# A change to a kernel

A Trainium2 kernel in Tile. Each change is traced through the code before it is run; then its result is given, and at the end why.

## The inputs

The reference program's inputs, by name, type and shape:

~~~text
x: float32 [3125, 256]
src: int32 [53125]
dst: int32 [53125]
edge_attr_3: float32 [53125, 3]
edge_type_8: int32 [53125]
L0_gnn_Wl1: float32 [256, 256]
L0_gnn_Wr1: float32 [256, 256]
L0_gnn_att1: float32 [4, 64]
L0_gnn_b1: float32 [256]
L0_gnn_Wl2: float32 [256, 256]
L0_gnn_Wr2: float32 [256, 256]
L0_gnn_att2: float32 [1, 256]
L0_gnn_b2: float32 [256]
L0_ffn_W_fx: float32 [256, 512]
L0_ffn_b_fx: float32 [512]
L0_ffn_W_x: float32 [256, 512]
L0_ffn_b_x: float32 [512]
L0_ffn_W_slice: float32 [64, 64]
L0_ffn_b_slice: float32 [64]
L0_ffn_W_q: float32 [64, 64]
L0_ffn_W_k: float32 [64, 64]
L0_ffn_W_v: float32 [64, 64]
L0_ffn_W_out: float32 [512, 256]
L0_ffn_b_out: float32 [256]
L0_ffn_temperature: float32 [1, 8, 1, 1]
L1_gnn_weight: float32 [8, 256, 256]
L1_gnn_h_bias: float32 [256]
L1_gnn_loop_weight: float32 [256, 256]
L1_ffn_W_gat: float32 [256, 16]
L1_ffn_att_src: float32 [4, 4]
L1_ffn_att_dst: float32 [4, 4]
L1_ffn_b_gat: float32 [16]
L1_ffn_ln_gamma: float32 [16]
L1_ffn_ln_beta: float32 [16]
L1_ffn_W1: float32 [4, 256, 512]
L1_ffn_b1: float32 [4, 512]
L1_ffn_W2: float32 [4, 512, 256]
L1_ffn_b2: float32 [4, 256]
L1_ffn_edge_index: int32 [2, 65536]
L2_gnn_W1: float32 [256, 256]
L2_gnn_b1: float32 [256]
L2_gnn_W2: float32 [256, 256]
L2_gnn_b2: float32 [256]
L2_ffn_router_w: float32 [32, 256]
L2_ffn_router_b: float32 [32]
L2_ffn_W1: float32 [32, 256, 64]
L2_ffn_b1: float32 [32, 64]
L2_ffn_W2: float32 [32, 64, 256]
L2_ffn_b2: float32 [32, 256]
L3_gnn_W: float32 [256, 256]
L3_gnn_a_src: float32 [8, 32]
L3_gnn_a_dst: float32 [8, 32]
L3_gnn_edge_W: float32 [256, 3]
L3_gnn_edge_b: float32 [256]
L3_gnn_bias: float32 [256]
L3_ffn_Wg: float32 [256, 8]
L3_ffn_bg: float32 [8]
L3_ffn_W1: float32 [8, 256, 1024]
L3_ffn_b1: float32 [8, 1024]
L3_ffn_W2: float32 [8, 1024, 256]
L3_ffn_b2: float32 [8, 256]
~~~

## The kernel

This version passes the check below. Parts that the changes do not touch are left out, as marked.

~~~python
import itertools
import math
from contextlib import ExitStack
from types import SimpleNamespace
import concourse.bass as bass
import concourse.tile as tile
from concourse import mybir
from concourse._compat import with_exitstack
from concourse.masks import make_identity
F32 = mybir.dt.float32
BF16 = mybir.dt.bfloat16
I32 = mybir.dt.int32
# ... lines 13 to 17 left out
P = 128
D = 256
KD = D // P
N = 3125
NT = (N + P - 1) // P
NP = NT * P
# ... lines 24 to 30 left out
CHUNKS = [(c, min(512, NP - c)) for c in range(0, NP, 512)]
def n_edge_tiles(n_edges):
    return (n_edges + NT * (P - 1)) // P
def parts(tc, a, k, X, XNT):
    nc = tc.nc
    dram, ident, ident_b, lane, ones = k.dram, k.ident, k.ident_b, k.lane, k.ones
# ... lines 37 to 44 left out
    def spread(ap, shape):
        return ap[:, :, None].to_broadcast(shape)
    def root(pool, v, shape, least, name):
        s = pool.tile(shape, F32, name=name + "_s")
        nc.scalar.activation(s, v, AF.Sqrt)
        r = pool.tile(shape, F32, name=name + "_r")
        root_from(s, v, r, least)
        return r
# ... lines 53 to 60 left out
        with tc.tile_pool(name="tp", bufs=4, space=PSUM) as tp:
# ... lines 62 to 70 left out
        with tc.tile_pool(name="ln", bufs=1) as lp:
# ... lines 72 to 110 left out
        nc.vector.tensor_scalar(past, d_i, float(N), None, op0=ALU.is_ge)
# ... lines 112 to 121 left out
        before = sp.tile([P, P], F32, name="before")
# ... lines 123 to 140 left out
        nc.vector.tensor_scalar(pos, w_f, float(NT), DROPPED, op0=ALU.is_ge, op1=ALU.mult)
# ... lines 142 to 151 left out
        nc.gpsimd.iota(tile_no, pattern=[[1, TW]], base=0, channel_multiplier=0,
                       allow_small_or_imprecise_dtypes=True)
# ... lines 154 to 178 left out
        with tc.tile_pool(name=name + "_k", bufs=1) as kp:
# ... lines 180 to 186 left out
        src, dst = a["L1_ffn_edge_index"][0], a["L1_ffn_edge_index"][1]
        with tc.tile_pool(name="route_p", bufs=1) as sp, tc.tile_pool(name="route_w", bufs=2) as sw, \
# ... lines 189 to 211 left out
    def gather(pool, table, width, idx, name="g"):
        g = pool.tile([P, width], F32, name=name)
        gather.last = nc.gpsimd.indirect_dma_start(out=g, out_offset=None, in_=table,
                                                  in_offset=bass.IndirectOffsetOnAxis(ap=idx, axis=0))
        return g
    def one_hot(pool, rec, t):
        oh = pool.tile([P, P], F32, name="oh")
# ... lines 219 to 221 left out
        nc.vector.scalar_tensor_tensor(out_, in_, 0.2, in_, op0=ALU.mult, op1=ALU.max)
    def softmax_edges(T, rec, win, table, width, H, C1, dst_feat, dst_w, logits, M, O, psum,
# ... lines 224 to 226 left out
        with tc.tile_pool(name="eg", bufs=LAG * STEPS + 2) as eg, \
                tc.tile_pool(name="ew", bufs=LAG * STEPS) as ew:
# ... lines 229 to 231 left out
            def steps(t):
# ... lines 233 to 255 left out
                pb = psum.tile([P, H, P], F32, name="pb", bufs=2 if nb == 1 else 1)
# ... lines 257 to 286 left out
                if H == 1:
                    last = nc.vector.scalar_tensor_tensor(ob, ob, ex[:, 1:2], ag, op0=ALU.mult, op1=ALU.add)
# ... lines 289 to 297 left out
    def sum_edges(T, rec, win, table, idx_word, acc, width, count=False):
        with tc.tile_pool(name="sg", bufs=6) as sg, tc.tile_pool(name="sw", bufs=3) as sw, \
# ... lines 300 to 302 left out
            for t in range(T):
# ... lines 304 to 306 left out
                g = gather(sg, table, width, rec_i[:, t, idx_word : idx_word + 1])
                oh = one_hot(sw, rec, t)
                ps = sps.tile([P, width + int(count)], F32, name="sum_ps")
                nc.tensor.matmul(ps[:, :width], oh, g, start=True, stop=True)
                if count:
                    nc.tensor.matmul(ps[:, width : width + 1], oh, ones[:, 0:1], start=True, stop=True)
# ... lines 313 to 348 stand in the diff
        st = pool.tile([E, NP], F32, name=name)
        with tc.tile_pool(name="rt", bufs=2, space=PSUM) as rp:
            for c, n in CHUNKS:
                ps = rp.tile([E, 512], F32, name="rt_ps")
                for i in range(n // P):
                    nc.tensor.transpose(ps[:, i * P : (i + 1) * P], s[:, c // P + i, :], ident)
                nc.vector.tensor_copy(st[:, c : c + n], ps[:, :n])
        return st
    def moe(E, F, gates, w1, b1, w2, b2):
        FC = F // P
        with tc.tile_pool(name="mw", bufs=2) as mw, tc.tile_pool(name="mc", bufs=1) as mc:
            b1_sb = mc.tile([P, E, FC], F32, name="b1_sb")
# ... lines 361 to 364 left out
            with tc.tile_pool(name="mps", bufs=3, space=PSUM) as mps, tc.tile_pool(name="mh", bufs=2) as mh:
# ... lines 366 to 369 left out
                for e in range(E):
# ... lines 371 to 374 left out
                    for c, n in CHUNKS:
                        ht = mh.tile([P, FC, 512], F32, name="ht")
# ... lines 377 to 390 left out
    def gatv2(wl, wr, att, H, rec, win, T, O):
        C = D // H
        table = dram.tile([NP, H * (C + 1)], F32, name=f"gat{H}")
        with tc.tile_pool(name="gp", bufs=1) as gp:
# ... lines 395 to 399 left out
            M = gp.tile([P, NT, H], F32, name="M")
            nc.vector.memset(O[:, :, :, C : C + 1], 1.0)
            att_v = att_r.rearrange("p (h c) -> p h c", h=H)
            def score(m, into):
                nc.vector.tensor_mul(m, m, att_v)
                nc.vector.tensor_reduce(into, m, AX.X, ALU.add)
            with tc.tile_pool(name="gw", bufs=2) as gw, tc.tile_pool(name="gps", bufs=2, space=PSUM) as gps:
# ... lines 407 to 427 left out
        with tc.tile_pool(name="l0", bufs=1) as lp, tc.tile_pool(name="l0w", bufs=2) as lw:
# ... lines 429 to 445 left out
        with tc.tile_pool(name="l0", bufs=1) as lp, tc.tile_pool(name="l0w", bufs=2) as lw:
# ... lines 447 to 455 left out
    def layer_slices():
        H, C, INNER = 8, 64, 512
        PR = H // 2
        with tc.tile_pool(name="sc", bufs=1) as sc, tc.tile_pool(name="sk", bufs=2) as sk:
# ... lines 460 to 527 left out
            at = sc.tile([P, PR, C], F32, name="at")
            vs = sc.tile([P, PR, P], F32, name="vs")
            with tc.tile_pool(name="atp", bufs=1, space=PSUM) as atp:
                for c in range(PR):
                    tb = sk.tile([P, P], F32, name="tb")
# ... lines 533 to 562 left out
                for c in range(PR):
                    tb = sk.tile([P, P], F32, name="tb")
# ... lines 565 to 591 left out
    def layer_rgcn(rec, win, T, deg):
        R = 8
        layernorm()
        table = dram.tile([R * NP, D], F32, name="rel")
        with tc.tile_pool(name="rc", bufs=1) as rc, tc.tile_pool(name="rw", bufs=2) as rw:
# ... lines 597 to 604 left out
            with tc.tile_pool(name="rps", bufs=4, space=PSUM) as rps:
                for t in range(NT):
                    hx = rw.tile([P, R, D], F32, name="hx")
                    for r in range(0, R, 2):
# ... lines 609 to 611 left out
                        if r % 4:
                            nc.scalar.copy(dst_, ps)
# ... lines 614 to 618 left out
                    node_matmul(ps, t, wl, slice(0, D))
                    nc.scalar.copy(acc[:, t, :D], ps)
            sum_edges(T, rec, win, table, 2, acc, D, count=True)
            nc.vector.tensor_scalar_add(deg, acc[:, :, D], 1.0)
            for t in range(NT):
# ... lines 624 to 656 stand in the diff
        WID = H * (C + 1) + H
        layernorm()
        table = dram.tile([NP, WID], F32, name="gmoe")
        with tc.tile_pool(name="gc", bufs=1) as gc:
            wg = kxn(a["L1_ffn_W_gat"], HC, gc, "wg")
            rows = {k: row(a["L1_ffn_" + k], HC, gc, k)
                    for k in ("att_src", "att_dst", "b_gat", "ln_gamma", "ln_beta")}
            S = [P, NT, HC]
            def all_nodes(k):
                return rows[k][:, None, :].to_broadcast(S)
            hg = gc.tile(S, F32, name="hg")
# ... lines 668 to 672 left out
            O = gc.tile([P, NT, H, C + 1], F32, name="O")
            nc.vector.memset(O[:, :, :, C : C + 1], 1.0)
            nc.vector.tensor_copy(O[:, :, :, :C], hg.rearrange("p t (h c) -> p t h c", h=H))
            tb = gc.tile([P, NT, WID], F32, name="tb")
            nc.vector.tensor_copy(tb[:, :, : H * (C + 1)], O.rearrange("p t h c -> p t (h c)"))
            tmp = gc.tile(S, F32, name="tmp")
# ... lines 679 to 684 left out
            M = gc.tile([P, NT, H], F32, name="M")
# ... lines 686 to 694 left out
            gates = gat_gates(gc, O, hg, tmp, rows)
            moe(4, 512, gates, a["L1_ffn_W1"], a["L1_ffn_b1"], a["L1_ffn_W2"], a["L1_ffn_b2"])
    def layer_gcn(rec, win, T, deg):
        with tc.tile_pool(name="nc_", bufs=1) as cp, tc.tile_pool(name="ncw", bufs=2) as cw:
# ... lines 699 to 733 left out
    def layer_switch():
        E, H = 32, 64
        PR = E // 2
        with tc.tile_pool(name="wc", bufs=1) as wc:
# ... lines 738 to 751 left out
            with tc.tile_pool(name="wr", bufs=1) as wr:
# ... lines 753 to 763 left out
            with tc.tile_pool(name="wps", bufs=3, space=PSUM) as wps, tc.tile_pool(name="wh", bufs=2) as wh:
                for c, n in CHUNKS:
                    ht = wh.tile([P, PR, 512], F32, name="hts")
# ... lines 767 to 783 left out
        H, C = 8, 32
# ... lines 785 to 787 left out
        with tc.tile_pool(name="ac", bufs=1) as ac:
# ... lines 789 to 796 left out
            O = ac.tile([P, NT, H, C + 1], F32, name="O")
# ... lines 798 to 843 left out
        E = 8
        with tc.tile_pool(name="fc", bufs=1) as fc:
# ... lines 846 to 858 left out
    with tc.tile_pool(name="gconst", bufs=1) as const:
# ... lines 860 to 881 left out
        with tc.tile_pool(name="rtp", bufs=1) as rtp:
# ... lines 883 to 891 left out
E = 53125
# ... lines 893 to 912 left out
KS = profile()
# ... lines 914 to 916 left out
BATCH = 5
# ... lines 918 to 924 left out
KR = [n - 1 for n in KS]
OFFR = [sum(KR[:g]) for g in range(NT)]
TOTR = sum(KR)
# ... lines 928 to 932 left out
def gather(nc, out_, table, idx):
    return nc.gpsimd.indirect_dma_start(out=out_, out_offset=None, in_=table, in_offset=index(idx))
def scatter(tc, group, table, idx, in_, **bounds):
    s = tc.nc.gpsimd.indirect_dma_start(out=table, out_offset=index(idx), in_=in_, in_offset=None, **bounds)
    tc.declare_no_dep(s.ins, group=group, reason="each node has a row of its own")
    tc.add_to_no_dep_group(group, s.ins)
def pipeline(tc, seq, bufs, lead, fetch, steps, tail, beside=None, pace=2):
    at = SimpleNamespace(fetched=0, step=0, live=0, tails=[])
    n = len(seq)
    def turn():
        for _ in range(2):
            if at.fetched < n and at.live < bufs and at.fetched <= at.step + lead:
                fetch(*seq[at.fetched])
                at.fetched += 1
                at.live += 1
        ended = None
        if at.step < at.fetched or at.fetched == n:
            for j, step in enumerate(steps):
                i = at.step - j
                if 0 <= i < n:
                    done = step(*seq[i])
                    if j == len(steps) - 1:
                        at.live -= done or 0
                        if seq[i][3]:
                            ended = tail(seq[i][0])
            at.step += 1
        for t in list(at.tails):
            done = next(t, None)
            if done is None:
                at.tails.remove(t)
            else:
                at.live -= done
        if ended:
            at.tails.append(ended)
        if beside:
            for _ in range(pace):
                next(beside, None)
# ... lines 970 to 1000 left out
    nc.gpsimd.iota(cls_f, pattern=[[1, DC]], base=0, channel_multiplier=0, allow_small_or_imprecise_dtypes=True)
    before = pool.tile([P, P], F32, name="before")
# ... lines 1003 to 1007 left out
    S = [R, DC, M]
    oh = pool.tile(S, F32, name="oh0")
# ... lines 1010 to 1050 left out
        for _ in range(4):
# ... lines 1052 to 1062 left out
    nc.gpsimd.iota(u, pattern=[[0, RJ // P], [1, P]], base=0, channel_multiplier=0)
# ... lines 1064 to 1066 left out
    nc.vector.tensor_scalar(here, d_i, float(N), None, op0=ALU.is_lt)
# ... lines 1068 to 1094 left out
    nc, dram, ident, ones = tc.nc, k.dram, k.ident, k.ones
# ... lines 1096 to 1100 left out
    with tc.tile_pool(name="pr", bufs=1) as pr, tc.tile_pool(name="prw", bufs=3) as prw, \
# ... lines 1102 to 1112 left out
        nc.gpsimd.iota(n_f, pattern=[[P, NT]], base=0, channel_multiplier=1,
                       allow_small_or_imprecise_dtypes=True)
# ... lines 1115 to 1128 left out
        S = pr.tile([P, NT + 1], F32, name="S")
# ... lines 1130 to 1134 left out
                rows = prw.tile([P, EJ], I32, name="rows", bufs=6)
# ... lines 1136 to 1149 left out
        nc.vector.tensor_scalar(real, n_f, float(N), None, op0=ALU.is_lt)
# ... lines 1151 to 1158 left out
        for _ in by_degree(tc, k, pr, lambda n: prp.tile([P, P], F32, name="s_ps", bufs=2)[:, :n], "perm", cls,
                           NP, KS, (n_f, S[:, :NT], deg), k.perm_d, bad[:, 0:1]):
# ... lines 1161 to 1178 left out
        at = pr.tile([EP, EJ, 3], F32, name="attr")
# ... lines 1180 to 1215 left out
def quick(ctx: ExitStack, tc: tile.TileContext, a: dict, out: bass.AP, k):
    nc, dram, ident, ones = tc.nc, k.dram, k.ident, k.ones
# ... lines 1218 to 1230 left out
    nc.gpsimd.iota(slot, pattern=[[1, KS[0]]], base=0, channel_multiplier=0,
                   allow_small_or_imprecise_dtypes=True)
# ... lines 1233 to 1235 left out
    def pid(g):
        return PRi[:, g, 0:1]
    def table_of(name, width, rows=NP + 1):
# ... lines 1239 to 1244 left out
        ps = psum.tile([P, KD, P], F32, name="tps", bufs=2)
# ... lines 1246 to 1248 left out
    def norm_pieces(pool, psum, gs, into=None, then=()):
# ... lines 1250 to 1252 left out
        var, s_, r = (pool.tile([P, n], F32, name="ln_" + k_) for k_ in ("var", "s", "r"))
# ... lines 1254 to 1275 left out
    def normed(pool, psum, gs, into=None):
        for _ in norm_pieces(pool, psum, gs, into):
# ... lines 1278 to 1282 left out
    def cleared(tin):
        r = tin.shape[0] // P
        for i in range(0, r, 8):
            n = min(8, r - i)
            nc.sync.dma_start(tin[i * P : (i + n) * P, :].rearrange("(r p) d -> p r d", p=P),
                              zeros[:, None, :].to_broadcast([P, n, D]))
            yield 0
    SWE, SWH = 32, 64
    sw_T, sw_in, sw_out = token_tables("sw", 1, SWE, P)
    E3, F3, R3 = 8, 1024, 2 * P
    FC3 = F3 // P
    T3, top_in, top_out = token_tables("top", 2, E3, R3)
    def expert_places(pool, psum, ohs, n_exp, rows, T, pos_i):
        M = NT * len(ohs)
        S = [P, n_exp, M]
        oh = pool.tile(S, F32, name="pl_oh")
# ... lines 1299 to 1303 left out
        before = pool.tile([P, P], F32, name="pl_before")
# ... lines 1305 to 1321 left out
        base = pool.tile([P, n_exp], F32, name="pl_base")
# ... lines 1323 to 1332 left out
        nc.gpsimd.iota(tile_no, pattern=[[1, TW]], base=0, channel_multiplier=0,
                       allow_small_or_imprecise_dtypes=True)
# ... lines 1335 to 1346 left out
    def in_turns(T, steps, beside=None, pace=None):
        with tc.manual_schedule():
            for s in range(T + max(d for _, d in steps)):
                for step, d in steps[::-1]:
                    if 0 <= s - d < T:
                        step(s - d)
                if beside:
                    for _ in range(pace(s)):
                        next(beside, None)
            if beside:
                for _ in beside:
                    pass
    def chunks(g, own=0):
        n = KS[g] + own
        return [(c, min(C4, n - c)) for c in range(0, n, C4)]
    def all_chunks(own=0):
        return [(g, c, n, c + n == KS[g] + own) for g in range(NT) for c, n in chunks(g, own)]
    def weigh(pool, psum, g, L, H, tiles, own=0):
# ... lines 1365 to 1375 left out
        den = pool.tile([P, H], F32, name="den")
# ... lines 1377 to 1405 left out
    def gat(H, table, own_rows, att, gp, mp, sp, psum, opened, finish, beside=None):
        W = D + H
        st = {}
        def fetch(g, c, n, last):
# ... lines 1410 to 1416 left out
        def own(g, c, n, last):
# ... lines 1418 to 1427 left out
        def score(g, c, n, last):
# ... lines 1429 to 1438 left out
    def plain_sum(table, idx, gp, psum, start, tail, beside=None):
        accs, tiles = {}, {}
        def fetch(g, c, n, last):
# ... lines 1442 to 1444 left out
        def add(g, c, n, last):
# ... lines 1446 to 1449 left out
            for s in range(n):
                nc.tensor.matmul(accs[g], ident, t[:, s, :], start=False, stop=(last and s == n - 1))
            return 1
        pipeline(tc, all_chunks(), 12, 8, fetch, (add,), lambda g: tail(g, accs.pop(g)), beside, 4)
    adj = dram.tile([NT, P, NT * P], BF16, name="adj")
    TILES, at = [], 0
    for g in range(NT):
        w = min(10, P // KS[g])
        n = -(-P // w)
        if at % P + n > P:
            at = -(-at // P) * P
        TILES.append((w, n, at))
        at += n
    TB = -(-at // P)
# ... lines 1464 to 1470 stand in the diff
            nc.gpsimd.iota(firsts[:, g, :], pattern=[[w, NJ]], base=w, channel_multiplier=0,
                           allow_small_or_imprecise_dtypes=True)
        j_f = pool.tile([P, 1], F32, name="ep_j")
# ... lines 1474 to 1483 stand in the diff
        pb = pool.tile([P, 2, TOT], F32, name="ep_pb")
        nc.vector.tensor_single_scalar(part, src, P - 1, op=ALU.bitwise_and)
        nc.vector.tensor_copy(pb[:, 0, :], part)
# ... lines 1487 to 1498 stand in the diff
            e = w * KS[g]
            full, rest = P // w, P % w * KS[g]
            rows = slots_of(g).rearrange("(s m) -> s m", s=2)
            r = at % P
            nc.sync.dma_start(W[r : r + full, at // P, :, :e],
                              rows[:, : full * e].rearrange("s (i e) -> i s e", e=e))
            if rest:
                nc.sync.dma_start(W[r + full : r + n, at // P, :, :rest],
                                  rows[:, full * e :].rearrange("s (i e) -> i s e", i=1))
        columns = wp.tile([P, 256], BF16, name="em_c")
# ... lines 1509 to 1553 stand in the diff
    csr_d = dram.tile([RQ * R2W + 48, 1], I32, name="csr_d")
    perm2_d = dram.tile([NP, 4], F32, name="perm2_d")
    def route_lists(pool, psum):
        keys = pool.tile([P, RJ + P], F32, name="rl_k")
# ... lines 1558 to 1565 left out
        at = keys[:, :P].bitcast(mybir.dt.uint32)
# ... lines 1567 to 1572 left out
        base = keys[:, 3 * P : 3 * P + 1]
        nc.gpsimd.iota(base, pattern=[[0, 1]], base=1, channel_multiplier=R1S, allow_small_or_imprecise_dtypes=True)
        nc.vector.tensor_scalar(at_f[:, :RQ], at_f[:, :RQ], base, None, op0=ALU.add)
        yield 0
        ps = psum.tile([P, W1], F32, name="lr", bufs=2)[:RQ, : 2 * P]
# ... lines 1578 to 1583 left out
    def route_pieces(pool):
        pieces = pool.tile([RQ, 2, P], I32, name="rp_at")
        nc.sync.dma_start(pieces, pieces_d)
        G = pool.tile([RQ, P, RC], F32, name="rp_g")
# ... lines 1588 to 1590 left out
    def route_merge(pool, psum, pieces, G):
        Gi = G.bitcast(I32)
        S = [RQ, P, RC]
# ... lines 1594 to 1613 left out
        ps = psum(2)
        nc.tensor.matmul(ps, ones, count, start=True, stop=True)
# ... lines 1616 to 1620 left out
        nc.gpsimd.iota(local, pattern=[[0, 1]], base=2 - 3400 + 24, channel_multiplier=25,
                       allow_small_or_imprecise_dtypes=True)
# ... lines 1623 to 1768 left out
    with tc.tile_pool(name="rt", bufs=1) as rt_pool:
# ... lines 1770 to 1776 left out
        with tc.tile_pool(name="sc", bufs=1) as sc:
# ... lines 1778 to 1899 left out
            with tc.tile_pool(name="sop", bufs=2, space=PSUM) as sop, tc.tile_pool(name="sk", bufs=2) as sk:
# ... lines 1901 to 1915 left out
                def rel_rows(g):
                    hx = sk.tile([P, 8 * D], F32, name="hx")
                    for r in range(0, 8, 2):
                        ps = sop.tile([P, 2 * D], F32, name="hx_ps")
                        f.node_matmul(ps, g, w, slice(r * D, (r + 2) * D))
                        if r % 4:
                            nc.scalar.copy(hx[:, r * D : (r + 2) * D], ps)
                        else:
                            nc.vector.tensor_copy(hx[:, r * D : (r + 2) * D], ps)
                    scatter(tc, "rel", rel_n, pid(g), hx)
# ... lines 1926 to 1928 left out
                    normed(sk, sop, gs)
                    for g in gs:
                        rel_rows(g)
        H, C = 4, 4
# ... lines 1933 to 1938 stand in the diff
            hb = f.row(a["L1_gnn_h_bias"], D, wp, "h_bias")
            wg = f.kxn(a["L1_ffn_W_gat"], HC, wp, "wg")
            at_r = wp.tile([P, 2, HC], F32, name="at_r")
            for i, n in enumerate(("att_src", "att_dst")):
                ap = a["L1_ffn_" + n]
                nc.sync.dma_start(at_r[:, i, :], bass.AP(tensor=ap.tensor, offset=ap.offset, ap=[[0, P], [1, HC]]))
# ... lines 1945 to 1947 left out
            def tail(g, acc):
                nc.vector.scalar_tensor_tensor(X[:, g, :], acc, 0.5 ** 0.5, X[:, g, :], op0=ALU.mult, op1=ALU.add)
                nc.vector.tensor_add(X[:, g, :], X[:, g, :], hb)
                if g % BATCH < BATCH - 1:
                    return
                yield 0
                gs = range(g - BATCH + 1, g + 1)
                yield from norm_pieces(sp, psum, gs)
                tbs = []
                for g_ in gs:
                    ps = psum.tile([P, HC], F32, name="hg_ps", bufs=2)
                    f.node_matmul(ps, g_, wg, slice(0, HC))
# ... lines 1960 to 1965 stand in the diff
                    nc.vector.tensor_reduce(tb[:, H * (C + 1) : H * (C + 3)],
                                            m.rearrange("p s (h c) -> p (s h) c", h=H), AX.X, ALU.add)
                    tbs.append(tb)
                    yield 0
                yield 0
                yield 0
                for g_, tb in zip(gs, tbs):
                    scatter(tc, "gm", gm, pid(g_), tb)
                    yield 0
            merge = route_merge(wp, lambda n: psum.tile([P, P], F32, name="m_ps")[:, :n], pieces, G)
            plain_sum(rel, relz, gp, psum, loop, tail, merge)
            for _ in merge:
                pass
# ... lines 1979 to 1992 stand in the diff
            own[g] = sp.tile([P, GW], F32, name="own", bufs=4)
            gather(nc, own[g], gm, PR2i[:, g, 0:1])
        def fetch(g):
            t = tiles[g] = gp.tile([P, KR[g] + 1, GW], F32, name="gt")
            for i in range(KR[g]):
                gather(nc, t[:, i, :], gm, recs2[:, OFFR[g] + i : OFFR[g] + i + 1])
# ... lines 1999 to 2004 stand in the diff
            nc.vector.tensor_add(L, t[:, :, H * (C + 1) : H * (C + 2)],
                                 own[g][:, None, H * (C + 2) : H * (C + 3)].to_broadcast([P, K + 1, H]))
            f.leaky(L, L)
            nc.vector.tensor_add(L[:, :K, :], L[:, :K, :], pen2[:, :, None].to_broadcast([P, K, H]))
            mx = sp.tile([P, H], F32, name="mx")
            nc.vector.tensor_reduce(mx, L.rearrange("p k h -> p h k"), AX.X, ALU.max)
            nc.vector.tensor_sub(L, L, mx[:, None, :].to_broadcast([P, K + 1, H]))
            nc.scalar.activation(L, L, AF.Exp)
        def add(g):
            K, t, L = KR[g], tiles.pop(g), Ls.pop(g)
            tv = t[:, :, : H * (C + 1)].rearrange("p k (h c) -> p k h c", h=H)
# ... lines 2016 to 2028 stand in the diff
        tb = gc.tile([P, NT, GW], F32, name="tbn")
        nc.sync.dma_start(tb, gm.rearrange("(t p) w -> p t w", p=P))
        O = gc.tile([P, NT, H, C + 1], F32, name="O")
        nc.vector.tensor_copy(O.rearrange("p t h c -> p t (h c)"), tb[:, :, : H * (C + 1)])
        AD = gc.tile([P, NT, H], F32, name="AD")
        nc.vector.tensor_copy(AD, tb[:, :, H * (C + 2) : H * (C + 3)])
        M = gc.tile([P, NT, H], F32, name="M")
        nc.vector.tensor_add(M, tb[:, :, H * (C + 1) : H * (C + 2)], AD)
# ... lines 2037 to 2040 left out
            f.leaky(l, l)
            return l
        with tc.tile_pool(name="gpe", bufs=1, space=PSUM) as gpe:
            f.softmax_edges(T, rec, win, gm, GW, H, C + 1, AD, H, logits, M, O, gpe)
# ... lines 2045 to 2058 stand in the diff
            w2 = pool.tile([P, FC, D], F32, name="x_w2")
            nc.sync.dma_start(w2, a["L1_ffn_W2"][e].rearrange("(f p) d -> p f d", p=P))
# ... lines 2061 to 2114 stand in the diff
        with tc.tile_pool(name="gc", bufs=1) as gc, tc.tile_pool(name="gx", bufs=2) as xp, \
                tc.tile_pool(name="gxp", bufs=1, space=PSUM) as psum:
            for _ in beside_gates(xp, gc, psum):
# ... lines 2118 to 2125 stand in the diff
            for e in range(4):
                nc.vector.scalar_tensor_tensor(X[:, g, :], y[:, e, :], gates[:, g, e : e + 1], X[:, g, :],
                                               op0=ALU.mult, op1=ALU.add)
    xnp = ctx.enter_context(tc.tile_pool(name="xnp", bufs=1))
    XNH = xnp.tile([P, NT, D + 8], F32, name="XN")
# ... lines 2131 to 2133 left out
    rs = dram.tile([SWE, SWH + 1, D + 1], F32, name="rs")
# ... lines 2135 to 2138 left out
    with tc.tile_pool(name="ng", bufs=3) as gp, tc.tile_pool(name="ns", bufs=3) as sp, \
            tc.tile_pool(name="nw", bufs=1) as wp, tc.tile_pool(name="nps", bufs=1, space=PSUM) as psum:
        rw = f.kxn(a["L2_ffn_router_w"], SWE, wp, "rws")
        rb = f.row(a["L2_ffn_router_b"], SWE, wp, "rbs")
        own = wp.tile([P, NT, D], F32, name="own")
        ws = [f.kxn(a[f"L2_gnn_W{i}"], D, wp, f"w{i}") for i in (1, 2)]
# ... lines 2145 to 2152 left out
        def edge_sum(table, tail):
            for gs in batches():
                b = slice(gs[0], gs[-1] + 1)
                F = sp.tile([P, BATCH, D], F32, name="F", bufs=2)
# ... lines 2157 to 2161 left out
            for g in range(NT):
                A = gp.tile([P, NT, P], BF16, name="adj_g")
# ... lines 2164 to 2174 left out
                s_ = sp.tile([P, D], F32, name="sum")
# ... lines 2176 to 2276 left out
        def hidden(j):
            ps = wps.tile([SWH, P], F32, name="wh_ps")
            for c in range(KD):
                nc.tensor.matmul(ps, ld[j][1][:, c, :], xt[j][:, c, :], start=(c == 0), stop=(c == KD - 1))
            xt.pop(j)
            ht[j] = hts[j % 3]
            nc.scalar.activation(ht[j][:SWH, :], ps, AF.Relu, bias=ld[j][2][:SWH, D:])
# ... lines 2284 to 2547 left out
~~~

## The check

Each version is built for the chip and then run in the instruction-level simulator with its race detector on. The run must end, and the outputs must be finite and agree with the reference within bounds. A version can fail by a data race, a semaphore race, a deadlock, NaN or inf, wrong values, a read of memory that it has not written, or a refusal by the build. The simulator fills memory that was never written with NaN and refuses most reads of bytes that still belong to an earlier tile. Tile gives a tile its slot at its first write; tiles of one tag take their slots in the order in which the code first writes them, while other ready work may be reordered; a deadlock over slots is found when the kernel is built.

## Change 1, to the kernel above

~~~diff
--- before.py
+++ after.py
@@ -313,36 +313,37 @@
                 ab = acc[:, bass.ds(bd, 1), :].rearrange("p a w -> p (a w)")
                 last_v.append(nc.vector.tensor_add(ab, ab, ps))
     def first_of(pool, s, best, iota_e, E, name):
-        oh = pool.tile([P, NT, E], F32, name=name)
-        at = pool.tile([P, NT], F32, name=name + "_at")
-        nc.vector.tensor_tensor(oh, s, spread(best, [P, NT, E]), ALU.not_equal)
+        oh = pool.tile([P, s.shape[1], E], F32, name=name)
+        at = pool.tile([P, s.shape[1]], F32, name=name + "_at")
+        nc.vector.tensor_tensor(oh, s, spread(best, [P, s.shape[1], E]), ALU.not_equal)
         nc.vector.scalar_tensor_tensor(oh, oh, 1000.0, iota_e, op0=ALU.mult, op1=ALU.add)
         nc.vector.tensor_reduce(at, oh, AX.X, ALU.min)
-        nc.vector.tensor_tensor(oh, iota_e, spread(at, [P, NT, E]), ALU.is_equal)
+        nc.vector.tensor_tensor(oh, iota_e, spread(at, [P, s.shape[1], E]), ALU.is_equal)
         return oh
     def places(pool, E):
         iota_e = pool.tile([P, NT, E], F32, name="iota_e")
         nc.gpsimd.iota(iota_e, pattern=[[0, NT], [1, E]], base=0, channel_multiplier=0,
                        allow_small_or_imprecise_dtypes=True)
         return iota_e
-    def top2_gates(pool, s, E):
-        iota_e = places(pool, E)
-        m1 = pool.tile([P, NT], F32, name="m1")
+    def top2_gates(pool, s, E, iota_e=None):
+        n = s.shape[1]
+        iota_e = places(pool, E) if iota_e is None else iota_e
+        m1 = pool.tile([P, n], F32, name="m1")
         nc.vector.tensor_reduce(m1, s, AX.X, ALU.max)
         o1 = first_of(pool, s, m1, iota_e, E, "o1")
         nc.vector.scalar_tensor_tensor(s, o1, -BIG, s, op0=ALU.mult, op1=ALU.add)
-        m2 = pool.tile([P, NT], F32, name="m2")
+        m2 = pool.tile([P, n], F32, name="m2")
         nc.vector.tensor_reduce(m2, s, AX.X, ALU.max)
         o2 = first_of(pool, s, m2, iota_e, E, "o2")
-        e2 = pool.tile([P, NT], F32, name="e2")
+        e2 = pool.tile([P, n], F32, name="e2")
         nc.vector.tensor_sub(e2, m2, m1)
         nc.scalar.activation(e2, e2, AF.Exp)
-        w1 = pool.tile([P, NT], F32, name="w1")
+        w1 = pool.tile([P, n], F32, name="w1")
         nc.vector.tensor_scalar_add(w1, e2, 1.0)
         nc.vector.reciprocal(w1, w1)
         nc.vector.tensor_mul(e2, e2, w1)
-        nc.vector.tensor_mul(o1, o1, spread(w1, [P, NT, E]))
-        nc.vector.tensor_mul(o2, o2, spread(e2, [P, NT, E]))
+        nc.vector.tensor_mul(o1, o1, spread(w1, [P, n, E]))
+        nc.vector.tensor_mul(o2, o2, spread(e2, [P, n, E]))
         nc.vector.tensor_add(o1, o1, o2)
         return o1
     def rows_t(pool, s, E, name):
@@ -624,33 +625,33 @@
                 nc.vector.scalar_tensor_tensor(X[:, t, :], acc[:, t, :D], 0.5 ** 0.5, X[:, t, :],
                                                op0=ALU.mult, op1=ALU.add)
                 nc.vector.tensor_add(X[:, t, :], X[:, t, :], hb)
-    def gat_gates(gc, O, hg, tmp, rows):
+    def gat_gates(gc, O, hg, tmp, rows, iota_e=None):
         H, C = 4, 4
-        HC = H * C
-        S = [P, NT, HC]
+        HC, n = H * C, O.shape[1]
+        S = [P, n, HC]
         def all_nodes(k):
             return rows[k][:, None, :].to_broadcast(S)
-        den = gc.tile([P, NT, H], F32, name="den")
+        den = gc.tile([P, n, H], F32, name="den")
         nc.vector.tensor_scalar_add(den, O[:, :, :, C], 1e-16)
         nc.vector.reciprocal(den, den)
         for h in range(H):
-            nc.vector.tensor_mul(hg[:, :, h * C : (h + 1) * C], O[:, :, h, :C], spread(den[:, :, h], [P, NT, C]))
+            nc.vector.tensor_mul(hg[:, :, h * C : (h + 1) * C], O[:, :, h, :C], spread(den[:, :, h], [P, n, C]))
         nc.vector.tensor_add(hg, hg, all_nodes("b_gat"))
-        mu = gc.tile([P, NT], F32, name="mu")
+        mu = gc.tile([P, n], F32, name="mu")
         nc.vector.tensor_reduce(mu, hg, AX.X, ALU.add)
         nc.vector.tensor_scalar(mu, mu, 1.0 / HC, None, op0=ALU.mult)
         nc.vector.tensor_sub(hg, hg, spread(mu, S))
         nc.vector.tensor_mul(tmp, hg, hg)
         nc.vector.tensor_reduce(mu, tmp, AX.X, ALU.add)
         nc.vector.tensor_scalar(mu, mu, 1.0 / HC, 1e-5, op0=ALU.mult, op1=ALU.add)
-        r = root(gc, mu, [P, NT], 1e-12, "gln")
+        r = root(gc, mu, [P, n], 1e-12, "gln")
         nc.vector.tensor_mul(hg, hg, spread(r, S))
         nc.vector.tensor_mul(hg, hg, all_nodes("ln_gamma"))
         nc.vector.tensor_add(hg, hg, all_nodes("ln_beta"))
-        sc = gc.tile([P, NT, C], F32, name="sc")
+        sc = gc.tile([P, n, C], F32, name="sc")
         nc.vector.tensor_reduce(sc, hg.rearrange("p t (h c) -> p t c h", h=H), AX.X, ALU.add)
         nc.vector.tensor_scalar(sc, sc, 1.0 / H, None, op0=ALU.mult)
-        return top2_gates(gc, sc, C)
+        return top2_gates(gc, sc, C, iota_e)
     def layer_gat_moe(rec, win, T):
         H, C = 4, 4
         HC = H * C
@@ -1464,7 +1465,8 @@
     slots_d = dram.tile([2 * P * TOT], F32, name="slots_d")
     def slots_of(g):
         return slots_d[2 * P * OFF[g] : 2 * P * OFF[g + 1] if g + 1 < NT else 2 * P * TOT]
-    def edge_places(pool):
+    t_at = q.tile([P, NT], F32, name="t_at")
+    with tc.tile_pool(name="ep", bufs=1) as pool:
         NJ = max(n for _, n, _ in TILES)
         firsts = pool.tile([P, NT, NJ], F32, name="ep_first")
         for g, (w, _, _) in enumerate(TILES):
@@ -1474,10 +1476,11 @@
         nc.gpsimd.iota(j_f, pattern=[[0, 1]], base=0, channel_multiplier=1, allow_small_or_imprecise_dtypes=True)
         past = pool.tile([P, NT, NJ], F32, name="ep_past")
         nc.vector.tensor_scalar(past, firsts, j_f, None, op0=ALU.is_le)
-        t = pool.tile([P, NT], F32, name="ep_t")
+        t = t_at
         nc.vector.tensor_reduce(t, past, AX.X, ALU.add)
         nc.vector.scalar_tensor_tensor(t, t, -1.0, firsts[:, :, 0], op0=ALU.mult, op1=ALU.mult)
         nc.vector.tensor_scalar(t, t, j_f, None, op0=ALU.add)
+    def edge_places(pool):
         src = pool.tile([P, TOT], I32, name="ep_s")
         nc.vector.tensor_copy(src, recs_i[:, :, 0])
         part = pool.tile([P, TOT], I32, name="ep_p")
@@ -1487,12 +1490,12 @@
         nc.vector.tensor_single_scalar(src, src, 7, op=ALU.logical_shift_right)
         for g, (w, _, _) in enumerate(TILES):
             o = slice(OFF[g], OFF[g] + KS[g])
-            nc.vector.tensor_scalar(pb[:, 1, o], src[:, o], float(w), t[:, g : g + 1], op0=ALU.mult, op1=ALU.add)
+            nc.vector.tensor_scalar(pb[:, 1, o], src[:, o], float(w), t_at[:, g : g + 1], op0=ALU.mult, op1=ALU.add)
         nc.vector.scalar_tensor_tensor(pb[:, 1, :], pen, -512.0 / BIG, pb[:, 1, :], op0=ALU.mult, op1=ALU.add)
         for g in range(NT):
             o = slice(OFF[g], OFF[g] + KS[g])
             nc.sync.dma_start(slots_of(g).rearrange("(s p k) -> p s k", s=2, p=P), pb[:, :, o])
-    def edge_matrix(pool, wp, psum):
+    def edge_columns(wp, psum):
         W = wp.tile([P, TB, 2, P], F32, name="em_w")
         nc.vector.memset(W, 512.0)
         for g, (w, n, at) in enumerate(TILES):
@@ -1509,45 +1512,39 @@
         nc.gpsimd.iota(columns, pattern=[[1, 256]], base=0, channel_multiplier=0,
                        allow_small_or_imprecise_dtypes=True)
         cols = wp.tile([P, TB, 2, P], BF16, name="em_cols")
-        yield 0
-        yield 0
-        for b in range(TB):
-            ps = psum.tile([P, 2, 256], F32, name="em_ps", bufs=2)
-            for s in range(2):
-                nc.tensor.transpose(ps[:, s, :P], W[:, b, s, :], ident)
-            nc.scalar.copy(cols[:, b, :, :], ps[:, :, :P])
-        yield 0
-        hots = {}
-        def one_hots(g):
-            w, n, at = TILES[g]
-            e, z = w * KS[g], w * NT
-            part = pool.tile([e, n, P], BF16, name="em_p")
-            block = pool.tile([e, n, z], BF16, name="em_b")
-            m = slice(at % P, at % P + n)
-            for t, s, c in ((part, 0, P), (block, 1, z)):
-                nc.vector.tensor_tensor(t, columns[:e, None, :c].to_broadcast([e, n, c]),
-                                        cols[:e, at // P, s, m][:, :, None].to_broadcast([e, n, c]), ALU.is_equal)
-            hots[g] = part, block
-        def blocks(g):
-            w, n, _ = TILES[g]
-            z = w * NT
-            part, block = hots.pop(g)
-            A = pool.tile([P, NT, P], BF16, name="em_a")
-            for i in range(0, n, 2):
-                ps = psum.tile([P, 2, 256], F32, name="em_ps", bufs=2)
-                for j in range(min(2, n - i)):
-                    nc.tensor.matmul(ps[:, j, :z], part[:, i + j, :], block[:, i + j, :], start=True, stop=True)
-                    t0 = (i + j) * w
-                    c = min(w, P - t0)
-                    nc.scalar.copy(A[:, :, t0 : t0 + c], ps[:, j, :z].rearrange("p (b t) -> p b t", t=w)[:, :, :c])
-            hots[g] = A
-        for g in range(NT + 2):
-            if g < NT:
-                one_hots(g)
-            if 0 <= g - 1 < NT:
-                blocks(g - 1)
-            if 0 <= g - 2 < NT:
-                nc.sync.dma_start(adj[g - 2], hots.pop(g - 2).rearrange("p b j -> p (b j)"))
+        def turn():
+            for b in range(TB):
+                ps = psum.tile([P, 2, 256], F32, name="em_ps", bufs=3)
+                for s in range(2):
+                    nc.tensor.transpose(ps[:, s, :P], W[:, b, s, :], ident)
+                nc.scalar.copy(cols[:, b, :, :], ps[:, :, :P])
+        return cols, columns, turn
+    def one_hots(pool, cols, columns, g):
+        w, n, at = TILES[g]
+        e, z = w * KS[g], w * NT
+        part = pool.tile([e, n, P], BF16, name="em_p")
+        block = pool.tile([e, n, z], BF16, name="em_b")
+        m = slice(at % P, at % P + n)
+        for t, s, c in ((part, 0, P), (block, 1, z)):
+            nc.vector.tensor_tensor(t, columns[:e, None, :c].to_broadcast([e, n, c]),
+                                    cols[:e, at // P, s, m][:, :, None].to_broadcast([e, n, c]), ALU.is_equal)
+        return part, block
+    def edge_blocks(psum, g, part, block, A):
+        w, n, _ = TILES[g]
+        z = w * NT
+        for i in range(0, n, 2):
+            ps = psum.tile([P, 2, 256], F32, name="em_ps", bufs=3)
+            m = min(2, n - i)
+            for j in range(m):
+                nc.tensor.matmul(ps[:, j, :z], part[:, i + j, :], block[:, i + j, :], start=True, stop=True)
+            t0 = i * w
+            by_tile = ps[:, :m, :z].rearrange("p i (b t) -> p b i t", t=w)
+            if t0 + m * w <= P:
+                nc.scalar.copy(A[:, :, t0 : t0 + m * w].rearrange("p b (i t) -> p b i t", t=w), by_tile)
+            else:
+                for j in range(m):
+                    c = min(w, P - t0 - j * w)
+                    nc.scalar.copy(A[:, :, t0 + j * w : t0 + j * w + c], by_tile[:, :, j, :c])
             yield 0
     sorted1 = dram.tile([P, R1S], F32, name="sorted1")
     pieces_d = dram.tile([RQ, 2, P], I32, name="pieces_d")
@@ -1933,6 +1930,8 @@
         HC = H * C
         GW = 32
         gm = dram.tile([NP, GW], F32, name="gm")
+        place = rt_pool.tile([P, NT], I32, name="place")
+        nc.gpsimd.iota(place, pattern=[[1, NT]], base=0, channel_multiplier=NT)
         with tc.tile_pool(name="rg", bufs=12) as gp, tc.tile_pool(name="rs", bufs=2) as sp, \
                 tc.tile_pool(name="rc", bufs=1) as wp, tc.tile_pool(name="rcp", bufs=1, space=PSUM) as psum:
             wl = f.kxn(a["L1_gnn_loop_weight"], D, wp, "w_loop")
@@ -1960,6 +1959,7 @@
                     tb = sp.tile([P, GW], F32, name="tb", bufs=2 * BATCH)
                     tv = tb[:, : H * (C + 1)].rearrange("p (h c) -> p h c", h=H)
                     nc.vector.memset(tb, 1.0)
+                    nc.vector.tensor_copy(tb.bitcast(I32)[:, H * (C + 3) : H * (C + 3) + 1], place[:, g_ : g_ + 1])
                     nc.scalar.copy(tv[:, :, :C], ps.rearrange("p (h c) -> p h c", h=H))
                     m = sp.tile([P, 2, HC], F32, name="m2")
                     nc.vector.tensor_mul(m, ps[:, None, :].to_broadcast([P, 2, HC]), at_r)
@@ -1979,14 +1979,21 @@
     gd = dram.tile([NP, C], F32, name="gd")
     def gate_rows(gc):
         return {n: f.row(a["L1_ffn_" + n], HC, gc, n) for n in ("b_gat", "ln_gamma", "ln_beta")}
-    def gates_by_slots(gc, gp, sp, beside):
+    def gates_by_slots(gc, gp, sp, beside, pieces):
         rows = gate_rows(gc)
         PR2 = gc.tile([P, NT, 4], F32, name="PR2")
         nc.sync.dma_start(PR2, perm2_d.rearrange("(t p) w -> p t w", p=P))
         PR2i = PR2.bitcast(I32)
         recs2 = gc.tile([P, TOTR], I32, name="recs2")
         O = gc.tile([P, NT, H, C + 1], F32, name="O")
-        own, tiles, Ls = {}, {}, {}
+        own, tiles, Ls, gates = {}, {}, {}, {}
+        at = gc.tile([P, NT], I32, name="own_at")
+        hg = gc.tile([P, BATCH, HC], F32, name="hg")
+        tmp = gc.tile([P, BATCH, HC], F32, name="tmp")
+        iota_c = gc.tile([P, BATCH, C], F32, name="iota_c")
+        nc.gpsimd.iota(iota_c, pattern=[[0, BATCH], [1, C]], base=0, channel_multiplier=0,
+                       allow_small_or_imprecise_dtypes=True)
+        out_ = gc.tile([P, NT, C], F32, name="gates_o")
         def begin(g):
             o, K = OFFR[g], KR[g]
             gather(nc, recs2[:, o : o + K], csr_d, PR2i[:, g, 1:2])
@@ -1999,6 +2006,7 @@
             nc.scalar.copy(t[:, KR[g], :], own[g])
         def score(g):
             K, t = KR[g], tiles[g]
+            nc.vector.tensor_copy(at[:, g : g + 1], own[g].bitcast(I32)[:, H * (C + 3) : H * (C + 3) + 1])
             L = Ls[g] = sp.tile([P, K + 1, H], F32, name="L")
             pen2 = sp.tile([P, K], F32, name="pen2")
             nc.vector.tensor_scalar(pen2, slot[:, :K], PR2[:, g, 2:3], -BIG, op0=ALU.is_ge, op1=ALU.mult)
@@ -2016,13 +2024,20 @@
             nc.vector.tensor_mul(tv, tv, L[:, :, :, None].to_broadcast([P, K + 1, H, C + 1]))
             nc.vector.tensor_reduce(O[:, g, :, :].rearrange("p h c -> p (h c)"),
                                     t[:, :, : H * (C + 1)].rearrange("p k c -> p c k"), AX.X, ALU.add)
-        in_turns(NT, ((begin, 0), (fetch, 1), (score, 2), (add, 3)), beside,
-                     lambda s: 2 if s < 10 else 1)
-        hg = gc.tile([P, NT, HC], F32, name="hg")
-        tmp = gc.tile([P, NT, HC], F32, name="tmp")
-        gates = f.gat_gates(gc, O, hg, tmp, rows)
-        for g in range(NT):
-            scatter(tc, "gd", gd, PR2i[:, g, 0:1], gates[:, g, :])
+        def send(g):
+            scatter(tc, "gd", gd, at[:, g : g + 1], out_[:, g, :])
+        def close(g):
+            if g % BATCH == BATCH - 1:
+                b = slice(g - BATCH + 1, g + 1)
+                nc.vector.tensor_copy(out_[:, b, :], f.gat_gates(gc, O[:, b, :, :], hg, tmp, rows, iota_c))
+        def send_earlier(g):
+            if g < NT - 2 * BATCH:
+                send(g)
+        done = [-(-pieces * sum(KR[:s_ + 1]) * 21 // (20 * TOTR)) for s_ in range(NT)]
+        in_turns(NT, ((begin, 0), (fetch, 1), (score, 2), (add, 3), (close, 3), (send_earlier, 9)), beside,
+                 lambda s_: done[min(s_, NT - 1)] - (done[min(s_, NT) - 1] if s_ else 0))
+        for g in range(NT - 2 * BATCH, NT):
+            send(g)
     def gates_by_tiles(gc):
         rows = gate_rows(gc)
         rec, win, T = f.sort_edges("route", gc, *(a["L1_ffn_edge_index"][i] for i in range(2)), P, None)
@@ -2045,14 +2060,20 @@
         hg = gc.tile([P, NT, HC], F32, name="hg")
         tmp = gc.tile([P, NT, HC], F32, name="tmp")
         gates_n = f.gat_gates(gc, O, hg, tmp, rows)
-        nc.sync.dma_start(gd.rearrange("(t p) w -> p t w", p=P), gates_n)
+        gn = dram.tile([NP, C], F32, name="gn")
+        nc.sync.dma_start(gn.rearrange("(t p) w -> p t w", p=P), gates_n)
+        gates = gc.tile([P, NT, C], F32, name="gates_o")
+        for g in range(NT):
+            gather(nc, gates[:, g, :], gn, pid(g))
+        nc.sync.dma_start(gd.rearrange("(p t) w -> p t w", p=P), gates)
     each_d = dram.tile([4, NP, D], F32, name="each_d")
-    def experts(pool, wp, psum):
+    def beside_gates(pool, wp, psum):
         EX, F = 4, 512
         FC = F // P
         b1_sb = wp.tile([P, EX, FC], F32, name="x_b1")
         nc.sync.dma_start(b1_sb, a["L1_ffn_b1"].rearrange("e (f p) -> p e f", p=P))
-        ws, bs, hts, ys = {}, {}, {}, {}
+        ws, hts, os_, ys, hots, As = {}, {}, {}, {}, {}, {}
+        units = [(e, c0, n) for e in range(EX) for c0, n in CHUNKS]
         def load(e):
             w1 = pool.tile([P, KD, F], F32, name="x_w1")
             nc.sync.dma_start(w1, a["L1_ffn_W1"][e].rearrange("(k p) f -> p k f", p=P))
@@ -2061,54 +2082,75 @@
             b2 = pool.tile([P, D], F32, name="x_b2")
             nc.sync.dma_start(b2, a["L1_ffn_b2"][e : e + 1, :].to_broadcast([P, D]))
             ws[e] = w1, w2, b2
-        def hidden(e, c0, n):
-            ht = hts[e, c0] = pool.tile([P, FC, 512], F32, name="x_h")
+        def hidden(u):
+            e, c0, n = units[u]
+            ht = hts[u] = pool.tile([P, FC, 512], F32, name="x_h")
             for f_ in range(FC):
                 ps = psum.tile([P, 512], F32, name="x_ps", bufs=3)
                 for c in range(KD):
                     nc.tensor.matmul(ps[:, :n], ws[e][0][:, c, f_ * P : (f_ + 1) * P], XNT[:, c, c0 : c0 + n],
                                      start=(c == 0), stop=(c == KD - 1))
                 nc.scalar.activation(ht[:, f_, :n], ps[:, :n], AF.Gelu, bias=b1_sb[:, e, f_ : f_ + 1])
-        def back(e, c0, n):
-            ht = hts.pop((e, c0))
-            y = ys[e, c0] = pool.tile([P, 4, D], F32, name="x_y")
+                yield 0
+        def back(u):
+            e, c0, n = units[u]
+            ht = hts.pop(u)
             for i in range(0, n // P, 2):
                 z = min(2, n // P - i)
                 ps = psum.tile([P, 2, D], F32, name="x_o", bufs=2)
+                os_.setdefault(u, []).append((i, z, ps))
                 for j in range(z):
                     for f_ in range(FC):
                         nc.tensor.matmul(ps[:, j, :], ht[:, f_, (i + j) * P : (i + j + 1) * P], ws[e][1][:, f_, :],
                                          start=(f_ == 0), stop=(f_ == FC - 1))
-                nc.vector.tensor_add(y[:, i : i + z, :], ps[:, :z, :], ws[e][2][:, None, :].to_broadcast([P, z, D]))
-        def store(e, c0, n):
-            nc.sync.dma_start(each_d[e, c0 : c0 + n, :].rearrange("(i p) d -> p i d", p=P),
-                              ys.pop((e, c0))[:, : n // P, :])
-        units = [(e, c0, n) for e in range(EX) for c0, n in CHUNKS]
+                    yield 0
+        def biased(u):
+            y = ys[u] = pool.tile([P, 4, D], F32, name="x_y")
+            for i, z, ps in os_.pop(u):
+                nc.vector.tensor_add(y[:, i : i + z, :], ps[:, :z, :],
+                                     ws[units[u][0]][2][:, None, :].to_broadcast([P, z, D]))
+        def store(u):
+            e, c0, n = units[u]
+            nc.sync.dma_start(each_d[e, c0 : c0 + n, :].rearrange("(i p) d -> p i d", p=P), ys.pop(u)[:, : n // P, :])
         load(0)
-        yield 0
-        for i in range(len(units) + 2):
-            if i % len(CHUNKS) == 1 and i // len(CHUNKS) + 1 < EX:
+        cols, columns, turn = edge_columns(wp, psum)
+        clear = itertools.chain(cleared(sw_in), cleared(top_in))
+        U = len(units)
+        for i in range(U + 3):
+            if i % len(CHUNKS) == 2 and i // len(CHUNKS) + 1 < EX:
                 load(i // len(CHUNKS) + 1)
-            if i < len(units):
-                hidden(*units[i])
-            if 0 <= i - 1 < len(units):
-                back(*units[i - 1])
-            if 0 <= i - 2:
-                store(*units[i - 2])
+            if 0 <= i - 2 < U:
+                biased(i - 2)
+            if i == 2:
+                turn()
+            if 3 <= i < NT + 3:
+                hots[i - 3] = one_hots(pool, cols, columns, i - 3)
+            g = i - 4
+            products = iter(())
+            if 0 <= g < NT:
+                As[g] = pool.tile([P, NT, P], BF16, name="em_a")
+                products = edge_blocks(psum, g, *hots.pop(g), As[g])
+            work = [hidden(i)] if i < U else []
+            if 0 <= i - 1 < U:
+                work.append(back(i - 1))
+            for _ in itertools.chain(*work):
+                next(products, None)
+            for _ in products:
+                pass
+            if 0 <= i - 3 < U:
+                store(i - 3)
+            if 0 <= g - 1 < NT:
+                nc.sync.dma_start(adj[g - 1], As.pop(g - 1).rearrange("p b j -> p (b j)"))
+            next(clear, None)
             yield 0
-    def beside_gates(pool, wp, psum):
-        work = [edge_matrix(pool, wp, psum), experts(pool, wp, psum), cleared(sw_in), cleared(top_in)]
-        while work:
-            for w in list(work):
-                if next(w, None) is None:
-                    work.remove(w)
-            yield 0
+        for _ in clear:
+            pass
     v = nc.values_load(k.flag2[0:1, 0:1], min_val=0, max_val=1)
     with tc.If(v == 0) as c2:
         with tc.tile_pool(name="gc", bufs=1) as gc, tc.tile_pool(name="gq", bufs=4) as gp, \
                 tc.tile_pool(name="gr", bufs=2) as sp, tc.tile_pool(name="gx", bufs=2) as xp, \
                 tc.tile_pool(name="gxp", bufs=1, space=PSUM) as psum:
-            gates_by_slots(gc, gp, sp, beside_gates(xp, gc, psum))
+            gates_by_slots(gc, gp, sp, beside_gates(xp, gc, psum), 4 * len(CHUNKS) + 3)
     with c2.Else():
         with tc.tile_pool(name="gc", bufs=1) as gc:
             gates_by_tiles(gc)
@@ -2118,8 +2160,7 @@
                 pass
     with tc.tile_pool(name="ge", bufs=1) as gc, tc.tile_pool(name="gy", bufs=4) as gp:
         gates = gc.tile([P, NT, C], F32, name="gates")
-        for g in range(NT):
-            gather(nc, gates[:, g, :], gd, pid(g))
+        nc.sync.dma_start(gates, gd.rearrange("(p t) w -> p t w", p=P))
         for g in range(NT):
             y = gp.tile([P, 4, D], F32, name="y")
             nc.sync.dma_start(y, each_d[:, g * P : (g + 1) * P, :].rearrange("e p d -> p e d"))
~~~

### Trace

1. The diff in order. `first_of`, `top2_gates`, `gat_gates`: NT becomes a shape read from the operand, and `iota_e` is optional. `edge_places`: the `firsts`/`past`/`t` part moves ahead into a pool `ep`, result `t_at` in pool `q`. `edge_matrix` is split into `edge_columns`, `one_hots`, `edge_blocks`, with `em_ps` at three buffers. New `place` tile in `rt_pool`, copied as I32 into column 28 of `tb`, so into `gm`. `gates_by_slots`: batch tiles `hg`, `tmp`, `iota_c`, new `at`, `out_`, steps `close` and `send_earlier`, new pace. `gates_by_tiles`: a bounce through `gn`, then gathers by `pid`. `experts` and `edge_matrix` merge into `beside_gates`. The final read of `gd` becomes one DMA by `(p t)`.

2. Shape generalisation. In `gates_by_slots`, `O[:, b, :, :]` is [128, 5, 4, 5], so n = 5. `hg`, `tmp` and `iota_c` have 5 in dim 1, and `S` is [P, 5, 16]. `s.shape[1]` of `sc` is 5. In `gates_by_tiles` and the old layer path n is 25 and `iota_e` is None, which yields the old `places`. All shapes agree.

3. `t_at`. Its producer lines run when the `ep` pool opens, before `edge_places` can be called, and it is read as `t_at[:, g : g + 1]`. It lives in `q`, whose opening is left out. The bytes are written by `tensor_reduce(t, past, ...)` through the alias `t = t_at`. Nothing breaks here.

4. Column 28 of `gm`. `place[p, g] = 25p + g`, at most 127*25+24 = 3199. `H * (C + 3)` = 28, below GW = 32. Does a later write overlay it? `tv` covers 0:20 and the reduce covers 20:28, while the memset precedes it. The copy is I32 to I32, and values below 2^24 are exact in the fp32 datapath (the Trainium skill, "VectorE: DVE Perf Modes"). Only columns 0:28 take part in the softmax. The overlay question closes at `tb[:, H * (C + 1) : H * (C + 3)]`.

5. Row numbering. The row of `gm` for node pid(g)[p] holds 25p+g. `own[g]` fetches it by the second permutation, `at` takes the integer, and the scatter puts the gates in row 25p+g of `gd`. The reader uses `"(p t) w -> p t w"`, the same numbering. The tile path writes `gn` by node, gathers by `pid(g)`, and stores by `(p t)`, again in agreement.

6. PSUM of the merged `beside_gates`. `em_ps` [P,2,256] fp32 is 2 KiB, one bank, times 3; `x_ps` is 3 banks; `x_o` [P,2,256] is 2 banks. The total is 8 of 8. `z = w * NT` is at most 250, below 256, so each product stays in its half. Both products in a bank are single matmuls with start=True that never accumulate later, so the cleared bits cost nothing.

7. Slots in `beside_gates`; pool `gx` has 2 buffers. CHUNKS has 7 entries (six of 512 and one of 128), so U = 28 and the loop makes 31 trips, equal to `4 * len(CHUNKS) + 3`.
   Trip 0: hidden(0). Trip 1: hidden(1), back(0). Trip 2: load(1), biased(0), `turn()`, hidden(2) in the slot back(0) freed. Trip 9: load(2) needs the slot of expert 0, whose last reader is biased(6) on trip 8.
   `x_o`: biased(i-2) precedes back(i-1), so two tiles suffice. `x_y`: biased(i-2) on trip i, store(i-3) on the same trip, and the tile two before is stored already.
   `em_p`/`em_b`: one_hots(i-3) while i-4 is consumed, two live. `em_a`: As[g] is taken while As[g-1] awaits its store, two live. Last: g = 24 on trip 28, stored on trip 29. No cycle over slots appears.

8. `edge_blocks` copy. For w = 10 and i = 0, the output is `A[:, :, 0:20]` as p b (i t), and the source is p b i t with m = 2; dims match. At the end, t0 + 20 > 128 falls to the per-j branch, with c = min(10, 128 - ...), for example 8 at t0 = 120. All 128 columns get written.

9. Pace. `done[24]` = ceil(31*21/20) = 33. For s = 25 the difference is done[24] - done[24] = 0, and for s > 25 it is also 0. Values are never negative. The rest is drained after the loop.

10. Order of the steps inside one turn. `in_turns` runs `for step, d in steps[::-1]`. The tuple is begin 0, fetch 1, score 2, add 3, close 3, send_earlier 9. Reversed, a turn makes send_earlier(s-9), close(s-3), add(s-3), score(s-2), fetch(s-1), begin(s).
    By hand: s = 3 runs close(0), which does nothing as 0 % 5 is not 4, then add(0) writes `O[:, 0]`. s = 4, 5, 6 write `O[:, 1]`, `O[:, 2]`, `O[:, 3]`. s = 7: close(4) comes first, since add and close share d = 3 and close stands later in the tuple.

11. Does anything else write `O[:, 4]` before close(4)? close(4) takes b = slice(0, 5) and calls `gat_gates`, whose first instruction is `tensor_scalar_add(den, O[:, :, :, C], 1e-16)`. The only writer of `O[:, 4]` in this function is add(4)'s `nc.vector.tensor_reduce(O[:, g, :, :]...)`, traced after it in the same turn. `O = gc.tile([P, NT, H, C + 1], ...)` has no memset here, unlike the other layers' O. Tile orders dependencies by the traced order, so the later write waits for the read, and `manual_schedule` wraps the whole loop. The read therefore meets bytes that this tile has not written: 20 words per partition for g = 4.
    The middle trip repeats it: s = 17, close(14) reads `O[:, 14]` before add(14). The last, s = 27, reads `O[:, 24]` before add(24).

12. Sends. send_earlier(0) is at s = 9, after close(4) at s = 7; send_earlier(4) is at s = 13. send_earlier(5) at s = 14 follows close(9) at s = 12. `out_` is written in time, although from the bad input of step 11. `at[:, g]` is written at s = g+2, well before.

13. Weighing. Slots, banks, numbering and shapes hold up. The one fault is certain on the `v == 0` branch on every schedule: close(4) reads O of slot group 4 ahead of its only write. Those bytes are either never-written fill or an earlier pool's remains, and SBUF has been used heavily by earlier pools. The forecast is a refused or unwritten read in `gat_gates`, with NaN in the gates as the less likely label.

Verdict before the run: it reads memory that it has not written, or goes out of bounds (chance of passing: 4 in 100).

### Result

The version read memory that it had not written, or went out of bounds.

~~~text
RuntimeError: Attempt to read data for sbuf tensor O_15075 (id: 1773) accessed memory that's potentially conflicting with
  - gt_8801 (line 1415, id: 1220)
  - rp_g_9460 (line 1584, id: 1316)
~~~

## Trying a fix

Steps 10 and 11 found this. The refused tensor `O_15075` (id 1773) is the `O` of step 11, whose unwritten words still belong to `gt_8801` (id 1220) and `rp_g_9460` (id 1316). The repair must make `add(g)` precede `close(g)`; swapping the tuple entries keeps every delay.

~~~diff
--- before.py
+++ after.py
@@ -2035,5 +2035,5 @@
                 send(g)
         done = [-(-pieces * sum(KR[:s_ + 1]) * 21 // (20 * TOTR)) for s_ in range(NT)]
-        in_turns(NT, ((begin, 0), (fetch, 1), (score, 2), (add, 3), (close, 3), (send_earlier, 9)), beside,
+        in_turns(NT, ((begin, 0), (fetch, 1), (score, 2), (close, 3), (add, 3), (send_earlier, 9)), beside,
                  lambda s_: done[min(s_, NT - 1)] - (done[min(s_, NT) - 1] if s_ else 0))
         for g in range(NT - 2 * BATCH, NT):
~~~

Walked backwards, the tuple now gives `send_earlier`, `add`, `close`, `score`, so on turn 7 `add(4)` fills `O[:, 4]` before `close(4)` reads groups 0 to 4; turns 12, 17, 22 and 27 follow suit. `send_earlier(0)` stays on turn 9, after `close(4)`. No tile or buffer is added, so space is unchanged. The risk is a second fault, in the sends or the merged expert work, that the early stop hid; a pass is likely. Chance of passing: 87 in 100.

The patched version passed the check.

The run confirms that `add` ahead of `close` at the same delay ends the refused read, and that no second fault was hidden behind it in what the check ran; the patched version was not run on a chip. The patch cures the fault and adds no order beyond the write before the read. It keeps all of the change, delays included. No run tested the other hunks alone, the bounce through `gn` in `gates_by_tiles` among them.

## Why change 1 failed

The check's rule decides: for most reads, a tile's bytes must be written through that tile before they are read. Tile keeps the traced order of a read and a later write of the same bytes, so it preserves a reversed pair. Before the change `gat_gates` was called once, after `in_turns` had returned, when every `add` had been traced.

A chip would be harmed too (not run). By the code, groups 4, 9, 14, 19 and 24 would take their gates from leftover bytes, and nothing recomputes `out_` before the scatter. No semaphore helps, since the read precedes the write in traced order.

The trace in hindsight. Step 10 decided it by applying `steps[::-1]` to two steps of equal delay, and step 11 found the unwritten `O[:, 4]`.

Two details are false. In step 8: "At the end, t0 + 20 > 128 falls to the per-j branch". For w = 10, n is 13, so at i = 12 m is 1. The test is `t0 + m * w`, 120 + 10 = 130. The branch taken and the width c = 8 stand. In step 9, "The rest is drained after the loop" is false: `beside_gates` yields 31 times and ends on the 32nd `next`, and the 33 calls made by turn 24 already exhaust it.

Recounted and right: 8 banks, 31 trips, done[24] = 33, row 3199 at most, and add(14) at s = 17.

Step 3 rested on the unprinted opening of `q`, and step 5 on the unprinted contents of `perm2_d`. The result settles step 13's doubt: the bytes belonged to earlier tiles. The patched version has the same numbering and slots, and passed with them.

To carry over. When a step is added to a software pipeline, take the order in which the driver runs the steps and check that every item a step reads was written in an earlier turn or earlier in the same turn. Do so at the first index where the step does real work. Two steps of equal delay are ordered only by the driver's walk, which here is the reverse of the tuple.
